# A change to a kernel

A Trainium2 kernel in raw Bass. Each change is traced through the code before it is run; then its result is given, and at the end why.

## The inputs

The reference program's inputs, by name, type and shape:

~~~text
x: float32 [2, 1024, 256]
ctx_1024: float32 [2, 77, 256]
L0_xattn_w_q: float32 [256, 256]
L0_xattn_w_k: float32 [256, 256]
L0_xattn_w_v: float32 [256, 256]
L0_xattn_w_o: float32 [256, 256]
L0_ffn_gate_w: float32 [8, 256]
L0_ffn_w1: float32 [8, 256, 256]
L0_ffn_w2: float32 [8, 256, 256]
L0_ffn_w3: float32 [8, 256, 256]
L0_ffn_sw1: float32 [256, 256]
L0_ffn_sw2: float32 [256, 256]
L0_ffn_sw3: float32 [256, 256]
L0_ffn_expert_bias: float32 [8]
~~~

## The kernel

This version passes the check below. Parts that the changes do not touch are left out, as marked.

~~~python
import numpy as np
import concourse.bass as bass
from concourse import mybir
F32 = mybir.dt.float32
F32R = mybir.dt.float32r
BF16 = mybir.dt.bfloat16
I32 = mybir.dt.int32
U32 = mybir.dt.uint32
ALU = mybir.AluOpType
ACT = mybir.ActivationFunctionType
AXX = mybir.AxisListType.X
P = 128
BATCH, SEQ, DIM = 2, 1024, 256
KEYS, HEADS = 77, 16
HD = DIM // HEADS
TOKENS = BATCH * SEQ
TILES = TOKENS // P
TILES_PER_BATCH = SEQ // P
KT = DIM // P
EXPERTS, TOPK = 8, 2
EPS = 1e-5
BANK = 512
HEADS_PER_BANK = 4
BANK_COLS = HEADS_PER_BANK * KEYS
HALF_COLS = HEADS * KEYS // 2
CHUNKS = -(-HEADS * KEYS // P)
PCOLS = CHUNKS * P
VHEADS = 3
VN = CHUNKS * VHEADS
HV = HD + 1
UP = 2 * DIM
EW = KT * UP + KT * DIM
REGION = TOKENS + P
ROW = DIM + 3
ID_EVEN, SCORE, ID_ODD = DIM, DIM + 1, DIM + 2
RESULTS = TOPK * TOKENS
TILES_B = TOPK * TOKENS // P + EXPERTS - 1
SPLIT_STEPS = 12
SPLIT = EXPERTS * EW // SPLIT_STEPS
SUM_BUFS = 4
LIST_BUFS = 4
FIRST, LAST = -2, TILES + 3
ROUTE_LINKS, ROUTE_SCORES = 10, 8
TABLE_COUNTS, TABLE_TILES = 2, 15
def head_base(c):
    return min(P * c // KEYS, HEADS - VHEADS)
def need(eng, semaphore, value):
    if not isinstance(value, int) or value > 0:
        eng.wait_ge(semaphore, value)
def live(known, shift):
    return known is None or 0 <= known + shift < TILES
def splitting(known):
    return known is None or 2 <= known < 2 + SPLIT_STEPS
def run_phase_a(eng, step):
    for i in range(FIRST, 4):
        step(i, i % 2, i, 0)
    for batch, (lo, hi) in enumerate(((4, TILES_PER_BATCH), (TILES_PER_BATCH, TILES - 2))):
        with eng.Fori(lo // 2, hi // 2) as turn:
            for par in range(2):
                step(turn * 2 + par, par, None, batch)
    for i in range(TILES - 2, LAST):
        step(i, i % 2, i, 1)
def run_phase_b(eng, step):
    for j in range(LIST_BUFS):
        step(j, j, j)
    with eng.Fori(1, (TILES_B - 3) // LIST_BUFS) as turn:
        for buf in range(LIST_BUFS):
            step(turn * LIST_BUFS + buf, buf, None)
    for j in range(TILES_B - 3, TILES_B):
        step(j, j % LIST_BUFS, j)
def cols(n, width=DIM):
    return bass.ds(n * width, width)
def v3(t, a):
    return t.rearrange("p (a b) -> p a b", a=a)
def layer_kernel(nc, x, ctxt, wqt, wkt, wvt, wot, gatet, bias, wffn, out):
    def sb(name, n, dt=F32):
        return nc.alloc_sbuf_tensor(name, [P, n], dt)
    lists = nc.dram_tensor("lists", [EXPERTS * REGION + P, ROW], F32, kind="Internal").ap()
    results = nc.dram_tensor("results", [RESULTS + 2 * P, DIM], F32, kind="Internal").ap()
    resid = sb("resid", TILES * DIM)
    wq, wk, wv, wo = (sb(n, KT * DIM) for n in ("wq", "wk", "wv", "wo"))
    gate_raw = sb("gate_raw", KT * EXPERTS)
    gate_hi = sb("gate_hi", KT * EXPERTS, F32R)
    gate_lo = sb("gate_lo", KT * EXPERTS, F32R)
    bias_b = sb("bias_b", EXPERTS)
    ctx_t = sb("ctx_t", KT * BATCH * 3 * KEYS)
    w_stage = sb("w_stage", 2 * SPLIT)
    w_hi = sb("w_hi", (EXPERTS + 1) * EW, F32R)
    w_lo = sb("w_lo", (EXPERTS + 1) * EW, F32R)
    k_raw = sb("k_raw", 2 * BATCH * KEYS)
    k_raw_hi = sb("k_raw_hi", 2 * BATCH * KEYS, F32R)
    k_raw_lo = sb("k_raw_lo", 2 * BATCH * KEYS, F32R)
# ... lines 93 to 97 left out
    val_mask = sb("val_mask", VN)
# ... lines 99 to 124 left out
    mask_bf, mask_sum = sb("mask_bf", EXPERTS, BF16), sb("mask_sum", EXPERTS, BF16)
    onehot, picked_r = sb("onehot", 2 * TOPK * EXPERTS), sb("picked_r", TOPK * EXPERTS)
    scores2, ranks2 = sb("scores2", TILES * TOPK), sb("ranks2", TOPK)
    dest_f, dest = sb("dest_f", TOPK), sb("dest", 2 * TOPK, I32)
    row_space = sb("row_space", LIST_BUFS * ROW)
    scaled = list_rows = row_space
    counts, counts_i = sb("counts", EXPERTS), sb("counts_i", EXPERTS, I32)
    over = sb("over", EXPERTS * TILES)
    n_tiles, end_tile, start_tile = (sb(n, EXPERTS) for n in ("n_tiles", "end_tile", "start_tile"))
    passed, passed_n = sb("passed", TILES_B * EXPERTS), sb("passed_n", TILES_B * EXPERTS)
    expert_f, before_f, row_f = (sb(n, TILES_B) for n in ("expert_f", "before_f", "row_f"))
    column_i, row_i = sb("column_i", TILES_B, I32), sb("row_i", TILES_B, I32)
    y_rows = sb("y_rows", 2 * DIM)
    meta = sb("meta", 2 * TILES_B)
    psum = nc.alloc_psum_tensor("psum", [P, 8 * BANK], F32)
    bank = [psum[:, n * BANK:(n + 1) * BANK] for n in range(8)]
    o_b, q_b, t_b, h_b = bank[4:8]
    hidden_b = (h_b, bank[0])
    score_view = (psum[:, 0:4 * BANK].rearrange("p (g c) -> p g c", g=4)[:, :, 0:BANK_COLS]
                  .rearrange("p g (h k) -> p g h k", k=KEYS))
    s = {name: nc.alloc_semaphore(name) for name in (
        "x0_in x_in ctx_in wk_in wq_in wv_in wo_in gate_in bias_in shared_in split_in0 split_in1 "
        "filled masked pads_done k_ps k_out k_low k_masked v_ps v_done gate_high gate_low "
        "shared_hi shared_lo split_hi split_lo "
        "ln1_step pow1 xn1 t1_ps t1_out q_ps q_high q_low s_ps maxed subbed exped pt_ps pt_out "
        "pv_ps inv_done normed ot_ps ot_out o_ps x1_done ln2_step pow2 xn2_done "
        "t2_ps x2_high x2_low h_ps tanh_h silu_done hid_done gate_ps tanh_g route_step scaled_done "
        "rank_ps rank_read scat0 scat1 ht_ps h_high h_low y_ps acc_done count_ps table_step dest_step pad_out "
        "b_in0 b_in1 b_in2 b_in3 b_t_ps b_x_high b_x_low b_h_ps b_silu b_hid b_ht_ps b_h_high b_h_low b_y_ps "
        "b_y b_meta b_out0 b_out1 c_in0 c_in1 c_in2 c_in3 c_first c_sum c_out").split()}
    split_in, scat = [s["split_in0"], s["split_in1"]], [s["scat0"], s["scat1"]]
    b_in, b_out = [s[f"b_in{n}"] for n in range(LIST_BUFS)], [s["b_out0"], s["b_out1"]]
    c_in = [s[f"c_in{n}"] for n in range(SUM_BUFS)]
    with nc.Block() as block:
        @block.sync
        def _(sp):
            sp.dma_start(ctx_t[:, :], ctxt).then_inc(s["ctx_in"], 16)
            sp.dma_start(wk[:, :], wkt).then_inc(s["wk_in"], 16)
            x_tiles = x.rearrange("(t p) d -> p t d", p=P)
            resid_tiles = resid[:, :].rearrange("p (t d) -> p t d", d=DIM)
            sp.dma_start(resid_tiles[:, 0:2, :], x_tiles[:, 0:2, :]).then_inc(s["x0_in"], 16)
            sp.dma_start(wv[:, :], wvt).then_inc(s["wv_in"], 16)
            sp.dma_start(wo[:, :], wot).then_inc(s["wo_in"], 16)
            for a in (2, 9):
                sp.dma_start(resid_tiles[:, a:a + 7, :], x_tiles[:, a:a + 7, :]).then_inc(s["x_in"], 16)
            sp.dma_start(w_stage[:, 0:EW], wffn[:, EXPERTS * EW:(EXPERTS + 1) * EW]).then_inc(s["shared_in"], 16)
            sp.wait_ge(s["shared_lo"], 1)
            for n in range(2):
                sp.dma_start(w_stage[:, n * SPLIT:(n + 1) * SPLIT],
                             wffn[:, n * SPLIT:(n + 1) * SPLIT]).then_inc(split_in[n], 16)
            with sp.Fori(0, SPLIT_STEPS // 2 - 1) as turn:
                for par in range(2):
                    sp.wait_ge(s["split_lo"], turn * 2 + par + 1)
                    sp.dma_start(w_stage[:, cols(par, SPLIT)],
                                 wffn[:, cols(turn * 2 + par + 2, SPLIT)]).then_inc(split_in[par], 16)
            sp.wait_ge(s["table_step"], TABLE_COUNTS)
            sp.wait_ge(s["pads_done"], 5)
            for e in range(EXPERTS):
                n_rows = sp.value_load(counts_i[0:1, e:e + 1], min_val=0, max_val=TOKENS)
                sp.dma_start(lists[bass.ds(n_rows + e * REGION, P), :], pad_rows[:, :]).then_inc(s["pad_out"], 16)
            sp.dma_start(lists[EXPERTS * REGION:, :], pad_rows[:, :]).then_inc(s["pad_out"], 16)
            sp.wait_ge(s["pad_out"], 16 * (EXPERTS + 1))
            for par in range(2):
                sp.wait_ge(scat[par], 16 * TOPK * (TILES // 2))
            sp.wait_ge(s["table_step"], TABLE_TILES)
            def load(j, buf, known):
                row = sp.value_load(row_i[0:1, bass.ds(j, 1)], min_val=0, max_val=EXPERTS * REGION)
                need(sp, s["b_t_ps"], j - LIST_BUFS + 1)
                need(sp, s["b_meta"], j - LIST_BUFS + 1)
                sp.dma_start(list_rows[:, cols(buf, ROW)], lists[bass.ds(row, P), :]).then_inc(b_in[buf], 16)
            run_phase_b(sp, load)
            for par in range(2):
                sp.wait_ge(b_out[par], 16 * ((TILES_B + 1 - par) // 2))
            token_rows = results[0:RESULTS, :].rearrange("(t k) d -> t (k d)", k=TOPK)
            for n in range(SUM_BUFS):
                sp.dma_start(sum_rows[:, cols(n, TOPK * DIM)], token_rows[cols(n, P), :]).then_inc(c_in[n], 16)
            with sp.Fori(1, TILES // SUM_BUFS) as turn:
                for n in range(SUM_BUFS):
                    t = turn * SUM_BUFS + n
                    sp.wait_ge(s["c_sum"], t - SUM_BUFS + 1)
                    sp.dma_start(sum_rows[:, cols(n, TOPK * DIM)], token_rows[cols(t, P), :]).then_inc(c_in[n], 16)
        @block.gpsimd
        def _(pool):
            fills = ((ident, 0.0), (head_of, 1.0), (val_mask, 1.0), (upper, 1.0), (ones, 1.0),
                     (minus_half, -0.5), (mask_sum, 0.0), (mask_bf, 0.0), (ones_e, 1.0))
            once = ((pad_rows, 0, ROW, 0.0), (xn2, DIM, DIM + 1, 1.0), (xn2, 2 * DIM + 1, 2 * DIM + 2, 1.0))
            for t, value in fills:
                pool.memset(t[:, :], value).then_inc(s["filled"], 1)
            pool.memset(probs[:, HEADS * KEYS:PCOLS], 0.0).then_inc(s["filled"], 1)
            for t, pitch, n in ((iota_e, 1, EXPERTS), (iota_m, P, TILES), (iota_j, 1, TILES_B)):
                pool.iota(t[:, :], pattern=[[pitch, n]], base=0, channel_multiplier=0,
                          allow_small_or_imprecise_dtypes=True).then_inc(s["filled"], 1)
            pool.wait_ge(s["filled"], 13)
            def cut(t, op, fill, base, pattern, per_partition):
                pool.affine_select(out=t, in_=t, compare_op=op, fill=fill, base=base, pattern=[pattern],
                                   channel_multiplier=per_partition).then_inc(s["masked"], 1)
            cut(ident[:, :], ALU.not_equal, 1.0, 0, [-1, P], 1)
            cut(head_of[:, :], ALU.is_ge, 0.0, 0, [-HD, 2 * HEADS_PER_BANK], 1)
            pool.wait_ge(s["masked"], 2)
            cut(head_of[:, :], ALU.is_ge, 0.0, HD - 1, [HD, 2 * HEADS_PER_BANK], -1)
            pool.wait_ge(s["masked"], 3)
            pool.tensor_tensor(head_mask[:, :], head_of[:, 0:HEADS_PER_BANK], head_of[:, HEADS_PER_BANK:],
                               ALU.add).then_inc(s["masked"], 1)
            for c in range(CHUNKS):
                cut(val_mask[:, cols(c, VHEADS)], ALU.is_ge, 0.0, P * c - KEYS * head_base(c),
                    [-KEYS, VHEADS], 1)
            pool.wait_ge(s["masked"], 4 + CHUNKS)
            for c in range(CHUNKS):
                cut(val_mask[:, cols(c, VHEADS)], ALU.is_ge, 0.0, KEYS * head_base(c) + KEYS - 1 - P * c,
                    [KEYS, VHEADS], -1)
            cut(upper[:, :], ALU.is_ge, 0.0, -1, [1, P], -1)
            for t, a, b, value in once:
                pool.memset(t[:, a:b], value).then_inc(s["pads_done"], 1)
            pool.wait_ge(s["pads_done"], 3)
            for a, extra in ((ID_EVEN, 0), (ID_ODD, P)):
                pool.iota(pad_rows[:, a:a + 1].bitcast(I32), pattern=[[0, 1]], base=RESULTS + extra,
                          channel_multiplier=1).then_inc(s["pads_done"], 1)
            pool.iota(ids[:, :], pattern=[[P * TOPK, TILES], [1, TOPK]], base=0,
                      channel_multiplier=TOPK).then_inc(s["pads_done"], 1)
            def scatter(par):
                for k in range(TOPK):
                    n = par * TOPK + k
                    pool.indirect_dma_start(
                        lists, bass.IndirectOffsetOnAxis(ap=dest[:, n:n + 1], axis=0),
                        scaled[:, cols(n, ROW)], None).then_inc(scat[par], 16)
            def step(i, par, known, _):
# ... lines 251 to 261 left out
                if known == -1:
                    pool.wait_ge(s["shared_hi"], 1)
                    pool.tensor_tensor(w_lo[:, cols(EXPERTS, EW)], w_stage[:, 0:EW],
                                       w_hi[:, cols(EXPERTS, EW)].bitcast(F32),
                                       ALU.subtract).then_inc(s["shared_lo"], 1)
                if splitting(known):
                    pool.wait_ge(s["split_hi"], i - 1)
                    pool.tensor_tensor(w_lo[:, cols(i - 2, SPLIT)], w_stage[:, cols(par, SPLIT)],
                                       w_hi[:, cols(i - 2, SPLIT)].bitcast(F32),
                                       ALU.subtract).then_inc(s["split_lo"], 1)
                if live(known, -2):
                    if known == 2:
                        pool.wait_ge(s["pads_done"], 6)
                    pool.wait_ge(s["route_step"], (i - 2) * ROUTE_LINKS + ROUTE_SCORES)
                    need(pool, scat[par], (i - 2 - par) * 8 * TOPK)
                    for k in range(TOPK):
# ... lines 278 to 281 left out
                        pool.tensor_tensor(scaled[:, a:a + DIM], xs[:, 0:DIM],
                                           score_k.to_broadcast([P, DIM]), ALU.mult).then_inc(s["scaled_done"], 1)
                        pool.tensor_tensor(scaled[:, a + SCORE:a + SCORE + 1], xs[:, DIM:DIM + 1],
                                           score_k, ALU.mult).then_inc(s["scaled_done"], 1)
                        id_k = ids[:, cols((i - 2) * TOPK + k, 1)]
                        pool.tensor_copy(scaled[:, a + ID_EVEN:a + ID_ODD + 1:2].bitcast(I32),
                                         id_k.to_broadcast([P, 2])).then_inc(s["scaled_done"], 1)
            run_phase_a(pool, step)
            for j in range(TILES_B):
                par = j % 2
                pool.wait_ge(s["b_y"], j + 1)
                index = meta[:, 2 * j + par:2 * j + par + 1].bitcast(I32)
                pool.indirect_dma_start(
                    results, bass.IndirectOffsetOnAxis(ap=index, axis=0),
                    y_rows[:, cols(par)], None).then_inc(b_out[par], 16)
        @block.scalar
        def _(act):
            act.dma_start(wq[:, :], wqt).then_inc(s["wq_in"], 16)
            act.dma_start(gate_raw[:, :], gatet).then_inc(s["gate_in"], 16)
            act.dma_start(bias_b[:, :], bias.partition_broadcast(P)).then_inc(s["bias_in"], 16)
            act.wait_ge(s["k_ps"], 1)
            act.activation(k_raw[:, :], h_b[:, 0:2 * BATCH * KEYS], ACT.Copy).then_inc(s["k_out"], 1)
            act.wait_ge(s["k_out"], 1)
            act.activation(k_raw_hi[:, :], k_raw[:, :], ACT.Copy).then_inc(s["k_out"], 1)
            act.wait_ge(s["gate_in"], 16)
            act.activation(gate_hi[:, :], gate_raw[:, :], ACT.Copy).then_inc(s["gate_high"], 1)
            def exponentials(i, g):
                act.wait_ge(s["subbed"], 2 * i + g + 1)
                part = probs[:, cols(g, HALF_COLS)]
                act.activation(part, part, ACT.Exp, scale=float(HD) ** -0.5).then_inc(s["exped"], 1)
            def step(i, par, known, _):
                if live(known, -1):
                    act.wait_ge(s["ot_ps"], i)
                    act.activation(attn_t[:, :], q_b[:, 0:DIM], ACT.Copy).then_inc(s["ot_out"], 1)
                if live(known, 1):
                    act.wait_ge(s["t1_ps"], i + 2)
                    act.activation(xn_t[:, :], q_b[:, 0:DIM], ACT.Copy).then_inc(s["t1_out"], 1)
                if live(known, -2):
                    act.wait_ge(s["t2_ps"], i - 1)
                    act.activation(x2_hi[:, 0:DIM], t_b[:, 0:DIM], ACT.Copy).then_inc(s["x2_high"], 1)
                if live(known, 1):
                    act.wait_ge(s["q_ps"], i + 2)
                    act.activation(q_hi[:, :], q_b[:, 0:DIM], ACT.Copy).then_inc(s["q_high"], 1)
                if live(known, 0):
                    exponentials(i, 0)
                if live(known, -2):
                    act.wait_ge(s["h_ps"], i - 1)
                    need(act, s["silu_done"], i - 2)
                    act.activation(act_s[:, :], h_b[:, 0:DIM], ACT.Tanh, scale=0.5).then_inc(s["tanh_h"], 1)
                if live(known, 0):
                    exponentials(i, 1)
                if live(known, -2):
                    act.wait_ge(s["gate_ps"], i - 1)
                    act.activation(th8[:, :], t_b[:, 0:EXPERTS], ACT.Tanh, scale=0.5).then_inc(s["tanh_g"], 1)
                if live(known, 0):
                    for g in range(3):
# ... lines 338 to 352 left out
            def x_high(j, par):
                act.wait_ge(s["b_t_ps"], j + 1)
                act.activation(x2_hi[:, cols(par)], q_b[:, 0:DIM], ACT.Copy).then_inc(s["b_x_high"], 1)
            def silu(j, par):
                act.wait_ge(s["b_h_ps"], j + 1)
                need(act, s["b_hid"], j)
                act.activation(act_s[:, :], hidden_b[par][:, 0:DIM], ACT.Silu).then_inc(s["b_silu"], 1)
            def step_b(j, buf, known):
                par = buf % 2
                act.wait_ge(s["b_ht_ps"], j + 1)
                act.activation(h_hi[:, :], t_b[:, 0:DIM], ACT.Copy).then_inc(s["b_h_high"], 1)
                if known is None or known + 3 < TILES_B:
                    x_high(j + 3, 1 - par)
# ... lines 366 to 383 left out
        def _(dve):
            tt, stt, ts = dve.tensor_tensor, dve.scalar_tensor_tensor, dve.tensor_scalar
            def chain(semaphore, before):
                count = [0]
                def link(ins, until=True):
                    count[0] += 1
                    ins.then_inc(semaphore, 1)
                    if until:
                        dve.wait_ge(semaphore, before + count[0])
                return link
            def values(b, source):
                dve.wait_ge(s["v_ps"], b + 1)
                view = v3(vals[:, cols(b, VN * HV)], VN)
                tt(view[:, :, 0:HD], v3(source[:, 0:VN * HD], VN),
                   val_mask[:, :].unsqueeze(2).to_broadcast([P, VN, HD]), ALU.mult).then_inc(s["v_done"], 1)
                dve.tensor_copy(view[:, :, HD:HV], val_mask[:, :].unsqueeze(2)).then_inc(s["v_done"], 1)
            dve.wait_ge(s["k_out"], 2)
            tt(k_raw_lo[:, :], k_raw[:, :], k_raw_hi[:, :].bitcast(F32), ALU.subtract).then_inc(s["k_low"], 1)
            dve.wait_ge(s["masked"], 4)
            dve.wait_ge(s["k_low"], 1)
            def keys(b):
                for half in range(2):
                    for raw, part in ((k_raw_hi, k_hi), (k_raw_lo, k_lo)):
                        tt(v3(part[:, cols(b * 2 + half, BANK_COLS)], HEADS_PER_BANK),
                           raw[:, cols(half * BATCH + b, KEYS)].bitcast(F32).unsqueeze(1)
                           .to_broadcast([P, HEADS_PER_BANK, KEYS]),
                           head_mask[:, :].unsqueeze(2).to_broadcast([P, HEADS_PER_BANK, KEYS]),
                           ALU.mult).then_inc(s["k_masked"], 1)
            def less_max(g):
                tt(probs[:, cols(g, HALF_COLS)].rearrange("p (b h k) -> p b h k", b=2, k=KEYS),
                   score_view[:, 2 * g:2 * g + 2, :, :],
                   v3(row_max[:, cols(g, HEADS // 2)], 2).unsqueeze(3)
                   .to_broadcast([P, 2, HEADS_PER_BANK, KEYS]), ALU.subtract).then_inc(s["subbed"], 1)
            def step(i, par, known, _):
                if live(known, -3):
# ... lines 419 to 421 left out
                    tt(v3(picked_r[:, :], TOPK), v3(onehot[:, cols(1 - par, TOPK * EXPERTS)], TOPK),
                       t_b[:, 0:EXPERTS].unsqueeze(1).to_broadcast([P, TOPK, EXPERTS]),
                       ALU.mult).then_inc(s["rank_read"], 1)
                if live(known, 0):
                    dve.wait_ge(s["s_ps"], i + 1)
                    dve.tensor_reduce(v3(row_max[:, :], 4), score_view, axis=AXX, op=ALU.max).then_inc(s["maxed"], 1)
                if live(known, -3):
                    dve.wait_ge(s["rank_read"], i - 2)
                    place(dve.tensor_reduce(ranks, v3(picked_r[:, :], TOPK), axis=AXX, op=ALU.add), until=False)
                if live(known, -2):
                    dve.wait_ge(s["x2_high"], i - 1)
                    tt(x2_lo[:, 0:DIM], t_b[:, 0:DIM], x2_hi[:, 0:DIM].bitcast(F32),
                       ALU.subtract).then_inc(s["x2_low"], 1)
                if live(known, 0):
                    dve.wait_ge(s["maxed"], i + 1)
# ... lines 437 to 500 left out
                if live(known, 2):
                    dve.wait_ge(s["pow1"], i + 3)
                    need(dve, s["t1_ps"], i + 2)
                    ts(xn[:, :], x0, mv1[:, 0:1], rstd1[:, :], ALU.subtract, ALU.mult).then_inc(s["xn1"], 1)
                if live(known, -2):
                    dve.wait_ge(s["route_step"], (i - 2) * ROUTE_LINKS + 4)
# ... lines 507 to 509 left out
                if live(known, 0):
                    dve.wait_ge(s["pv_ps"], i + 1)
                    o_heads = v3(o_b[:, 0:HEADS * HV], HEADS)
                    dve.reciprocal(row_inv[:, :].unsqueeze(2), o_heads[:, :, HD:HV]).then_inc(s["inv_done"], 1)
                if live(known, -2):
                    dve.wait_ge(s["route_step"], (i - 2) * ROUTE_LINKS + 6)
                    link(tt(v3(picked[:, :], TOPK), v3(hot, TOPK),
                            score[:, :].unsqueeze(1).to_broadcast([P, TOPK, EXPERTS]), ALU.mult), until=False)
                if live(known, 0):
                    dve.wait_ge(s["inv_done"], i + 1)
                    tt(v3(attn[:, :], HEADS), o_heads[:, :, 0:HD],
                       row_inv[:, :].unsqueeze(2).to_broadcast([P, HEADS, HD]), ALU.mult).then_inc(s["normed"], 1)
                if live(known, -2):
                    dve.wait_ge(s["route_step"], (i - 2) * ROUTE_LINKS + 7)
# ... lines 524 to 527 left out
                if live(known, -2):
                    dve.wait_ge(s["y_ps"], i - 1)
                    x2 = resid[:, cols(i - 2)]
                    tt(x2, x2, h_b[:, 0:DIM], ALU.add).then_inc(s["acc_done"], 1)
                    dve.wait_ge(s["route_step"], (i - 2) * ROUTE_LINKS + 9)
                    link(tt(mask_bf[:, :], hot0, hot1, ALU.add), until=False)
                if known == FIRST:
                    keys(0)
                    dve.wait_ge(s["masked"], 5 + 2 * CHUNKS)
                    values(0, t_b)
                    dve.wait_ge(s["gate_high"], 1)
                    tt(gate_lo[:, :], gate_raw[:, :], gate_hi[:, :].bitcast(F32), ALU.subtract).then_inc(s["gate_low"], 1)
                    dve.wait_ge(s["bias_in"], 16)
                    dve.wait_ge(s["filled"], 13)
                if known == 0:
                    keys(1)
                    values(1, h_b)
            run_phase_a(dve, step)
            link = chain(s["table_step"], 0)
            dve.wait_ge(s["count_ps"], 1)
            link(dve.tensor_copy(counts[:, :], t_b[:, 0:EXPERTS]))
            link(dve.tensor_copy(counts_i[:, :], counts[:, :]))
            link(tt(v3(over[:, :], EXPERTS), counts[:, :].unsqueeze(2).to_broadcast([P, EXPERTS, TILES]),
# ... lines 551 to 565 left out
            def x_low(j, par):
                dve.wait_ge(s["b_x_high"], j + 1)
                tt(x2_lo[:, cols(par)], q_b[:, 0:DIM], x2_hi[:, cols(par)].bitcast(F32),
                   ALU.subtract).then_inc(s["b_x_low"], 1)
            def keep_meta(j, buf):
                dve.wait_ge(s["b_t_ps"], j + 1)
                a = buf * ROW + (ID_EVEN, SCORE)[buf % 2]
                dve.tensor_copy(meta[:, cols(j, 2)].bitcast(I32),
                                list_rows[:, a:a + 2].bitcast(I32)).then_inc(s["b_meta"], 1)
            def hidden(j, par):
                dve.wait_ge(s["b_silu"], j + 1)
                need(dve, s["b_ht_ps"], j - 1)
                tt(hid[:, cols(par)], act_s[:, :], hidden_b[par][:, DIM:2 * DIM], ALU.mult).then_inc(s["b_hid"], 1)
            def step_b(j, buf, known):
                par = buf % 2
                dve.wait_ge(s["b_h_high"], j + 1)
                tt(h_lo[:, :], t_b[:, 0:DIM], h_hi[:, :].bitcast(F32), ALU.subtract).then_inc(s["b_h_low"], 1)
                if known is None or known + 3 < TILES_B:
                    x_low(j + 3, 1 - par)
                    keep_meta(j + 3, (buf + 3) % LIST_BUFS)
                if known is None or known + 2 < TILES_B:
                    hidden(j + 2, par)
# ... lines 588 to 593 left out
            with dve.Fori(0, TILES // SUM_BUFS) as turn:
                for n in range(SUM_BUFS):
                    t = turn * SUM_BUFS + n
                    acc, rows = resid[:, cols(t)], sum_rows[:, cols(n, TOPK * DIM)]
                    dve.wait_ge(c_in[n], turn * 16 + 16)
                    tt(acc, acc, rows[:, 0:DIM], ALU.add).then_inc(s["c_first"], 1)
                    dve.wait_ge(s["c_first"], t + 1)
                    tt(acc, acc, rows[:, DIM:], ALU.add).then_inc(s["c_sum"], 1)
        @block.tensor
        def _(pe):
            mm = pe.matmul
            def product(to, stationary, moving, start=True, stop=True):
                (ah, al), (bh, bl) = stationary, moving
                mm(to, ah, bl, start=start, stop=False)
                mm(to, al, bh, start=False, stop=False)
                return mm(to, ah, bh, start=False, stop=stop)
            def transposed(to, rows):
                for kt in range(KT):
                    last = pe.transpose(to[:, cols(kt, P)], rows[:, cols(kt, P)], ident[:, :])
                return last
            pe.wait_ge(s["ctx_in"], 16)
            pe.wait_ge(s["wk_in"], 16)
            for half in range(2):
                for kt in range(KT):
                    first_keys = (ctx_t[:, cols(kt, BATCH * 3 * KEYS)]
                                  .rearrange("p (b r) -> p b r", b=BATCH)[:, :, 0:KEYS])
                    last = mm(v3(h_b[:, cols(half, BATCH * KEYS)], BATCH),
                              wk[:, kt * DIM + half * P:kt * DIM + (half + 1) * P], first_keys,
                              start=kt == 0, stop=kt == KT - 1)
            last.then_inc(s["k_ps"], 1)
            def values(b, to):
                for c in range(CHUNKS):
                    for kt in range(KT):
                        a = (kt * BATCH + b) * 3 * KEYS + P * c % KEYS
                        w = kt * DIM + head_base(c) * HD
                        last = mm(to[:, cols(c, VHEADS * HD)], ctx_t[:, a:a + P],
                                  wv[:, w:w + VHEADS * HD], start=kt == 0, stop=kt == KT - 1)
                last.then_inc(s["v_ps"], 1)
            def scores(half, batch):
                for r in range(2):
                    rows = slice(64 * r, 64 * r + 64)
                    q = [t[rows, cols(half, P)] for t in (q_hi, q_lo)]
                    k = [t[rows, cols(batch * 2 + half, BANK_COLS)] for t in (k_hi, k_lo)]
                    last = product(bank[2 * half + r][:, 0:BANK_COLS], q, k)
                return last
            def step(i, par, known, batch):
                if live(known, 0):
                    if known == 0:
                        pe.wait_ge(s["k_masked"], 4)
                    if known is None and batch == 1:
                        pe.wait_ge(s["k_masked"], 8)
                    pe.wait_ge(s["q_low"], i + 1)
                    need(pe, s["pt_out"], 3 * i)
                    scores(0, batch)
                if live(known, -1):
                    pe.wait_ge(s["normed"], i)
                    transposed(q_b, attn).then_inc(s["ot_ps"], 1)
                if live(known, -3):
                    pe.wait_ge(s["route_step"], (i - 2) * ROUTE_LINKS)
                    mm(t_b[:, 0:EXPERTS], upper[:, :], mask_bf[:, :], start=True, stop=False)
                    mm(t_b[:, 0:EXPERTS], ones[:, :], mask_sum[:, :], start=False, stop=True).then_inc(s["rank_ps"], 1)
                if live(known, 0):
                    scores(1, batch).then_inc(s["s_ps"], 1)
                if live(known, 1):
                    if known == -1:
                        pe.wait_ge(s["masked"], 1)
                    pe.wait_ge(s["xn1"], i + 2)
                    need(pe, s["ot_out"], i)
                    transposed(q_b, xn).then_inc(s["t1_ps"], 1)
                if live(known, -2):
                    pe.wait_ge(s["xn2_done"], i - 1)
                    need(pe, s["rank_read"], i - 2)
                    transposed(t_b, xn2[:, cols(par, DIM + 1)]).then_inc(s["t2_ps"], 1)
                if live(known, -1):
                    if known == 1:
                        pe.wait_ge(s["wo_in"], 16)
                    pe.wait_ge(s["ot_out"], i)
                    for kt in range(KT):
                        last = mm(o_b[:, 0:DIM], attn_t[:, cols(kt, P)], wo[:, cols(kt)],
                                  start=kt == 0, stop=kt == KT - 1)
                    last.then_inc(s["o_ps"], 1)
                if live(known, 1):
                    if known == -1:
                        pe.wait_ge(s["wq_in"], 16)
                    pe.wait_ge(s["t1_out"], i + 2)
                    for half in range(2):
                        for kt in range(KT):
                            last = mm(q_b[:, cols(half, P)], wq[:, kt * DIM + half * P:kt * DIM + (half + 1) * P],
                                      xn_t[:, cols(kt, P)], start=kt == 0, stop=kt == KT - 1)
                    last.then_inc(s["q_ps"], 1)
                if live(known, -2):
                    if known == 2:
                        pe.wait_ge(s["shared_lo"], 1)
                        pe.wait_ge(s["gate_low"], 1)
                    pe.wait_ge(s["x2_low"], i - 1)
                    need(pe, s["acc_done"], i - 2)
                    for kt in range(KT):
                        w = EXPERTS * EW + kt * UP
                        last = product(h_b, [t[:, cols(kt, P)] for t in (x2_hi, x2_lo)],
                                       [t[:, w:w + UP] for t in (w_hi, w_lo)],
                                       start=kt == 0, stop=kt == KT - 1)
                    last.then_inc(s["h_ps"], 1)
                    for kt in range(KT):
                        last = product(t_b[:, 0:EXPERTS], [t[:, cols(kt, P)] for t in (x2_hi, x2_lo)],
                                       [t[:, cols(kt, EXPERTS)] for t in (gate_hi, gate_lo)],
                                       start=kt == 0, stop=kt == KT - 1)
                    last.then_inc(s["gate_ps"], 1)
                if live(known, 0):
                    if known == 0:
                        pe.wait_ge(s["filled"], 13)
                    for c in range(CHUNKS):
                        if c in (0, 4):
                            pe.wait_ge(s["exped"], 2 * i + 1 + c // 4)
                        last = pe.transpose(bank[c // 4][:, cols(c % 4, P)], probs[:, cols(c, P)], ident[:, :])
                        if c % 4 == 3 or c == CHUNKS - 1:
                            last.then_inc(s["pt_ps"], 1)
                if live(known, -2):
                    pe.wait_ge(s["hid_done"], i - 1)
                    pe.wait_ge(s["tanh_g"], i - 1)
                    transposed(t_b, hid).then_inc(s["ht_ps"], 1)
                if live(known, 0):
                    if known == 0:
                        pe.wait_ge(s["v_done"], 2)
                    if known is None and batch == 1:
                        pe.wait_ge(s["v_done"], 4)
                    need(pe, s["x1_done"], i)
                    for c in range(CHUNKS):
                        if c % 4 == 0:
                            pe.wait_ge(s["pt_out"], 3 * i + c // 4 + 1)
                        last = mm(o_b[:, head_base(c) * HV:(head_base(c) + VHEADS) * HV],
                                  probs_t[:, cols(c, P)], vals[:, cols(batch * CHUNKS + c, VHEADS * HV)],
                                  start=c == 0, stop=c == CHUNKS - 1, skip_group_check=True)
                    last.then_inc(s["pv_ps"], 1)
                if live(known, -2):
                    pe.wait_ge(s["h_low"], i - 1)
                    for kt in range(KT):
                        w = EXPERTS * EW + KT * UP + kt * DIM
                        last = product(h_b[:, 0:DIM], [t[:, cols(kt, P)] for t in (h_hi, h_lo)],
                                       [t[:, w:w + DIM] for t in (w_hi, w_lo)],
                                       start=kt == 0, stop=kt == KT - 1)
                    last.then_inc(s["y_ps"], 1)
                if known == FIRST:
                    pe.wait_ge(s["wv_in"], 16)
                    values(0, t_b)
                if known == 0:
                    pe.wait_ge(s["k_out"], 1)
                    values(1, h_b)
            run_phase_a(pe, step)
            pe.wait_ge(s["rank_read"], TILES)
            mm(t_b[:, 0:EXPERTS], ones[:, :], mask_sum[:, :], start=True, stop=False)
            mm(t_b[:, 0:EXPERTS], ones[:, :], mask_bf[:, :], start=False, stop=True).then_inc(s["count_ps"], 1)
            pe.wait_ge(s["split_lo"], SPLIT_STEPS)
            pe.wait_ge(s["table_step"], TABLE_TILES)
            def rows_transposed(j):
                need(pe, s["b_x_low"], j)
                pe.wait_ge(b_in[j % LIST_BUFS], 16 * (j // LIST_BUFS + 1))
                transposed(q_b, list_rows[:, cols(j % LIST_BUFS, ROW)]).then_inc(s["b_t_ps"], 1)
            def first_column(j):
                return pe.value_load(column_i[0:1, j:j + 1], min_val=0, max_val=(EXPERTS - 1) * EW)
            def gate_up(j, column):
                par = j % 2
                for kt in range(KT):
                    last = product(hidden_b[par], [t[:, par * DIM + kt * P:par * DIM + (kt + 1) * P] for t in (x2_hi, x2_lo)],
                                   [t[:, bass.ds(column + kt * UP, UP)] for t in (w_hi, w_lo)],
                                   start=kt == 0, stop=kt == KT - 1)
                last.then_inc(s["b_h_ps"], 1)
            rows_transposed(0)
            for j in range(2):
# ... lines 762 to 764 left out
            for j in range(TILES_B):
                pe.wait_ge(s["b_hid"], j + 1)
                transposed(t_b, hid[:, cols(j % 2)]).then_inc(s["b_ht_ps"], 1)
                if j + 3 < TILES_B:
                    rows_transposed(j + 3)
# ... lines 770 to 777 left out
                for kt in range(KT):
                    last = product(o_b[:, 0:DIM], [t[:, cols(kt, P)] for t in (h_hi, h_lo)],
                                   [t[:, bass.ds(column + KT * UP + kt * DIM, DIM)] for t in (w_hi, w_lo)],
                                   start=kt == 0, stop=kt == KT - 1)
                last.then_inc(s["b_y_ps"], 1)
_OUT = ((BATCH, SEQ, DIM), "float32")
def _partition_first(w_t):
    n = w_t.shape[-1]
    return np.ascontiguousarray(w_t.reshape(KT, P, n).transpose(1, 0, 2).reshape(P, KT * n))
def kernel(**inputs):
    import concourse.bacc as bacc
    from concourse.bass_utils import run_bass_kernel_spmd
    a = {k.removeprefix("L0_"): np.asarray(v) for k, v in inputs.items()}
    x = np.ascontiguousarray(a["x"].reshape(TOKENS, DIM))
    ctx = np.tile(a["ctx_1024"].transpose(2, 0, 1), (1, 1, 3)).reshape(DIM, BATCH * 3 * KEYS)
    def expert(w1, w3, w2):
        up = _partition_first(np.concatenate([w1.T, w3.T], axis=1))
        return np.concatenate([up, _partition_first(w2.T)], axis=1)
    experts = [expert(a["ffn_w1"][e], a["ffn_w3"][e], a["ffn_w2"][e]) for e in range(EXPERTS)]
    shared = expert(a["ffn_sw1"], a["ffn_sw3"], a["ffn_sw2"])
    arrays = {
# ... lines 799 to 809 left out
    args = [nc.dram_tensor(n, v.shape, mybir.dt.from_np(v.dtype), kind="ExternalInput").ap()
            for n, v in arrays.items()]
    out = nc.dram_tensor("out_x", (TOKENS, DIM), mybir.dt.from_np(np.dtype(_OUT[1])), kind="ExternalOutput").ap()
# ... lines 813 to 816 left out
~~~

## The check

Each version is built for the chip and then run in the instruction-level simulator with its race detector on. The run must end, and the outputs must be finite and agree with the reference within bounds. A version can fail by a data race, a semaphore race, a deadlock, NaN or inf, wrong values, a read of memory that it has not written, or a refusal by the build. The simulator fills memory that was never written with NaN and refuses most reads of bytes that still belong to an earlier tile.

## Change 1, to the kernel above

~~~diff
--- before.py
+++ after.py
@@ -76,6 +76,7 @@
     def sb(name, n, dt=F32):
         return nc.alloc_sbuf_tensor(name, [P, n], dt)
     lists = nc.dram_tensor("lists", [EXPERTS * REGION + P, ROW], F32, kind="Internal").ap()
+    value_rows = nc.dram_tensor("value_rows", [BATCH, HEADS * KEYS, HD], F32, kind="Internal").ap()
     results = nc.dram_tensor("results", [RESULTS + 2 * P, DIM], F32, kind="Internal").ap()
     resid = sb("resid", TILES * DIM)
     wq, wk, wv, wo = (sb(n, KT * DIM) for n in ("wq", "wk", "wv", "wo"))
@@ -83,7 +84,7 @@
     gate_hi = sb("gate_hi", KT * EXPERTS, F32R)
     gate_lo = sb("gate_lo", KT * EXPERTS, F32R)
     bias_b = sb("bias_b", EXPERTS)
-    ctx_t = sb("ctx_t", KT * BATCH * 3 * KEYS)
+    ctx_t = sb("ctx_t", KT * BATCH * KEYS)
     w_stage = sb("w_stage", 2 * SPLIT)
     w_hi = sb("w_hi", (EXPERTS + 1) * EW, F32R)
     w_lo = sb("w_lo", (EXPERTS + 1) * EW, F32R)
@@ -128,6 +129,8 @@
     dest_f, dest = sb("dest_f", TOPK), sb("dest", 2 * TOPK, I32)
     row_space = sb("row_space", LIST_BUFS * ROW)
     scaled = list_rows = row_space
+    v_raw = row_space[0:KEYS, 0:BATCH * DIM]
+    v_rows = row_space[:, BATCH * DIM:BATCH * DIM + BATCH * CHUNKS * HD]
     counts, counts_i = sb("counts", EXPERTS), sb("counts_i", EXPERTS, I32)
     over = sb("over", EXPERTS * TILES)
     n_tiles, end_tile, start_tile = (sb(n, EXPERTS) for n in ("n_tiles", "end_tile", "start_tile"))
@@ -144,7 +147,7 @@
                   .rearrange("p g (h k) -> p g h k", k=KEYS))
     s = {name: nc.alloc_semaphore(name) for name in (
         "x0_in x_in ctx_in wk_in wq_in wv_in wo_in gate_in bias_in shared_in split_in0 split_in1 "
-        "filled masked pads_done k_ps k_out k_low k_masked v_ps v_done gate_high gate_low "
+        "filled masked pads_done k_ps k_out k_low k_masked v_ps v_out v_stored v_in0 v_in1 v_done gate_high gate_low "
         "shared_hi shared_lo split_hi split_lo "
         "ln1_step pow1 xn1 t1_ps t1_out q_ps q_high q_low s_ps maxed subbed exped pt_ps pt_out "
         "pv_ps inv_done normed ot_ps ot_out o_ps x1_done ln2_step pow2 xn2_done "
@@ -158,16 +161,23 @@
     with nc.Block() as block:
         @block.sync
         def _(sp):
-            sp.dma_start(ctx_t[:, :], ctxt).then_inc(s["ctx_in"], 16)
-            sp.dma_start(wk[:, :], wkt).then_inc(s["wk_in"], 16)
             x_tiles = x.rearrange("(t p) d -> p t d", p=P)
             resid_tiles = resid[:, :].rearrange("p (t d) -> p t d", d=DIM)
+            sp.dma_start(wk[:, :], wkt).then_inc(s["wk_in"], 16)
             sp.dma_start(resid_tiles[:, 0:2, :], x_tiles[:, 0:2, :]).then_inc(s["x0_in"], 16)
             sp.dma_start(wv[:, :], wvt).then_inc(s["wv_in"], 16)
             sp.dma_start(wo[:, :], wot).then_inc(s["wo_in"], 16)
             for a in (2, 9):
                 sp.dma_start(resid_tiles[:, a:a + 7, :], x_tiles[:, a:a + 7, :]).then_inc(s["x_in"], 16)
             sp.dma_start(w_stage[:, 0:EW], wffn[:, EXPERTS * EW:(EXPERTS + 1) * EW]).then_inc(s["shared_in"], 16)
+            sp.wait_ge(s["v_stored"], 16)
+            sp.wait_ge(s["filled"], 14)
+            full, rest = divmod(HEADS * KEYS, P)
+            for b in range(BATCH):
+                to = v3(v_rows[:, cols(b, CHUNKS * HD)], CHUNKS)
+                sp.dma_start(to[:, 0:full, :], value_rows[b, 0:full * P, :]
+                             .rearrange("(c p) d -> p c d", p=P)).then_inc(s[f"v_in{b}"], 16)
+                sp.dma_start(to[0:rest, full, :], value_rows[b, full * P:, :]).then_inc(s[f"v_in{b}"], 16)
             sp.wait_ge(s["shared_lo"], 1)
             for n in range(2):
                 sp.dma_start(w_stage[:, n * SPLIT:(n + 1) * SPLIT],
@@ -211,10 +221,11 @@
             for t, value in fills:
                 pool.memset(t[:, :], value).then_inc(s["filled"], 1)
             pool.memset(probs[:, HEADS * KEYS:PCOLS], 0.0).then_inc(s["filled"], 1)
+            pool.memset(v_rows, 0.0).then_inc(s["filled"], 1)
             for t, pitch, n in ((iota_e, 1, EXPERTS), (iota_m, P, TILES), (iota_j, 1, TILES_B)):
                 pool.iota(t[:, :], pattern=[[pitch, n]], base=0, channel_multiplier=0,
                           allow_small_or_imprecise_dtypes=True).then_inc(s["filled"], 1)
-            pool.wait_ge(s["filled"], 13)
+            pool.wait_ge(s["filled"], 14)
             def cut(t, op, fill, base, pattern, per_partition):
                 pool.affine_select(out=t, in_=t, compare_op=op, fill=fill, base=base, pattern=[pattern],
                                    channel_multiplier=per_partition).then_inc(s["masked"], 1)
@@ -296,6 +307,7 @@
                     y_rows[:, cols(par)], None).then_inc(b_out[par], 16)
         @block.scalar
         def _(act):
+            act.dma_start(ctx_t[:, :], ctxt).then_inc(s["ctx_in"], 16)
             act.dma_start(wq[:, :], wqt).then_inc(s["wq_in"], 16)
             act.dma_start(gate_raw[:, :], gatet).then_inc(s["gate_in"], 16)
             act.dma_start(bias_b[:, :], bias.partition_broadcast(P)).then_inc(s["bias_in"], 16)
@@ -303,6 +315,11 @@
             act.activation(k_raw[:, :], h_b[:, 0:2 * BATCH * KEYS], ACT.Copy).then_inc(s["k_out"], 1)
             act.wait_ge(s["k_out"], 1)
             act.activation(k_raw_hi[:, :], k_raw[:, :], ACT.Copy).then_inc(s["k_out"], 1)
+            act.wait_ge(s["v_ps"], 1)
+            act.activation(v_raw, bank[0][0:KEYS, 0:BATCH * DIM], ACT.Copy).then_inc(s["v_out"], 1)
+            act.wait_ge(s["v_out"], 1)
+            act.dma_start(value_rows.rearrange("b (h k) d -> k b h d", k=KEYS),
+                          v_raw.rearrange("k (b h d) -> k b h d", b=BATCH, d=HD)).then_inc(s["v_stored"], 16)
             act.wait_ge(s["gate_in"], 16)
             act.activation(gate_hi[:, :], gate_raw[:, :], ACT.Copy).then_inc(s["gate_high"], 1)
             def exponentials(i, g):
@@ -391,16 +408,14 @@
                     if until:
                         dve.wait_ge(semaphore, before + count[0])
                 return link
-            def values(b, source):
-                dve.wait_ge(s["v_ps"], b + 1)
+            def values(b):
+                dve.wait_ge(s[f"v_in{b}"], 32)
                 view = v3(vals[:, cols(b, VN * HV)], VN)
-                tt(view[:, :, 0:HD], v3(source[:, 0:VN * HD], VN),
-                   val_mask[:, :].unsqueeze(2).to_broadcast([P, VN, HD]), ALU.mult).then_inc(s["v_done"], 1)
+                rows = v3(v_rows[:, cols(b, CHUNKS * HD)], CHUNKS)
+                for h in range(VHEADS):
+                    tt(view[:, h::VHEADS, 0:HD], rows, val_mask[:, h::VHEADS].unsqueeze(2)
+                       .to_broadcast([P, CHUNKS, HD]), ALU.mult).then_inc(s["v_done"], 1)
                 dve.tensor_copy(view[:, :, HD:HV], val_mask[:, :].unsqueeze(2)).then_inc(s["v_done"], 1)
-            dve.wait_ge(s["k_out"], 2)
-            tt(k_raw_lo[:, :], k_raw[:, :], k_raw_hi[:, :].bitcast(F32), ALU.subtract).then_inc(s["k_low"], 1)
-            dve.wait_ge(s["masked"], 4)
-            dve.wait_ge(s["k_low"], 1)
             def keys(b):
                 for half in range(2):
                     for raw, part in ((k_raw_hi, k_hi), (k_raw_lo, k_lo)):
@@ -532,16 +547,21 @@
                     dve.wait_ge(s["route_step"], (i - 2) * ROUTE_LINKS + 9)
                     link(tt(mask_bf[:, :], hot0, hot1, ALU.add), until=False)
                 if known == FIRST:
+                    dve.wait_ge(s["k_out"], 2)
+                    tt(k_raw_lo[:, :], k_raw[:, :], k_raw_hi[:, :].bitcast(F32), ALU.subtract).then_inc(s["k_low"], 1)
+                    dve.wait_ge(s["masked"], 4)
+                    dve.wait_ge(s["k_low"], 1)
                     keys(0)
-                    dve.wait_ge(s["masked"], 5 + 2 * CHUNKS)
-                    values(0, t_b)
                     dve.wait_ge(s["gate_high"], 1)
                     tt(gate_lo[:, :], gate_raw[:, :], gate_hi[:, :].bitcast(F32), ALU.subtract).then_inc(s["gate_low"], 1)
                     dve.wait_ge(s["bias_in"], 16)
-                    dve.wait_ge(s["filled"], 13)
+                    dve.wait_ge(s["filled"], 14)
+                if known == -1:
+                    dve.wait_ge(s["masked"], 5 + 2 * CHUNKS)
+                    values(0)
                 if known == 0:
                     keys(1)
-                    values(1, h_b)
+                    values(1)
             run_phase_a(dve, step)
             link = chain(s["table_step"], 0)
             dve.wait_ge(s["count_ps"], 1)
@@ -615,19 +635,16 @@
             pe.wait_ge(s["wk_in"], 16)
             for half in range(2):
                 for kt in range(KT):
-                    first_keys = (ctx_t[:, cols(kt, BATCH * 3 * KEYS)]
-                                  .rearrange("p (b r) -> p b r", b=BATCH)[:, :, 0:KEYS])
-                    last = mm(v3(h_b[:, cols(half, BATCH * KEYS)], BATCH),
-                              wk[:, kt * DIM + half * P:kt * DIM + (half + 1) * P], first_keys,
-                              start=kt == 0, stop=kt == KT - 1)
+                    last = mm(h_b[:, cols(half, BATCH * KEYS)],
+                              wk[:, kt * DIM + half * P:kt * DIM + (half + 1) * P],
+                              ctx_t[:, cols(kt, BATCH * KEYS)], start=kt == 0, stop=kt == KT - 1)
             last.then_inc(s["k_ps"], 1)
-            def values(b, to):
-                for c in range(CHUNKS):
+            def values():
+                pe.wait_ge(s["wv_in"], 16)
+                for b in range(BATCH):
                     for kt in range(KT):
-                        a = (kt * BATCH + b) * 3 * KEYS + P * c % KEYS
-                        w = kt * DIM + head_base(c) * HD
-                        last = mm(to[:, cols(c, VHEADS * HD)], ctx_t[:, a:a + P],
-                                  wv[:, w:w + VHEADS * HD], start=kt == 0, stop=kt == KT - 1)
+                        last = mm(bank[0][0:KEYS, cols(b)], ctx_t[:, cols(kt * BATCH + b, KEYS)],
+                                  wv[:, cols(kt)], start=kt == 0, stop=kt == KT - 1)
                 last.then_inc(s["v_ps"], 1)
             def scores(half, batch):
                 for r in range(2):
@@ -640,6 +657,7 @@
                 if live(known, 0):
                     if known == 0:
                         pe.wait_ge(s["k_masked"], 4)
+                        pe.wait_ge(s["v_out"], 1)
                     if known is None and batch == 1:
                         pe.wait_ge(s["k_masked"], 8)
                     pe.wait_ge(s["q_low"], i + 1)
@@ -700,7 +718,7 @@
                     last.then_inc(s["gate_ps"], 1)
                 if live(known, 0):
                     if known == 0:
-                        pe.wait_ge(s["filled"], 13)
+                        pe.wait_ge(s["filled"], 14)
                     for c in range(CHUNKS):
                         if c in (0, 4):
                             pe.wait_ge(s["exped"], 2 * i + 1 + c // 4)
@@ -713,9 +731,9 @@
                     transposed(t_b, hid).then_inc(s["ht_ps"], 1)
                 if live(known, 0):
                     if known == 0:
-                        pe.wait_ge(s["v_done"], 2)
+                        pe.wait_ge(s["v_done"], VHEADS + 1)
                     if known is None and batch == 1:
-                        pe.wait_ge(s["v_done"], 4)
+                        pe.wait_ge(s["v_done"], 2 * (VHEADS + 1))
                     need(pe, s["x1_done"], i)
                     for c in range(CHUNKS):
                         if c % 4 == 0:
@@ -732,12 +750,7 @@
                                        [t[:, w:w + DIM] for t in (w_hi, w_lo)],
                                        start=kt == 0, stop=kt == KT - 1)
                     last.then_inc(s["y_ps"], 1)
-                if known == FIRST:
-                    pe.wait_ge(s["wv_in"], 16)
-                    values(0, t_b)
-                if known == 0:
-                    pe.wait_ge(s["k_out"], 1)
-                    values(1, h_b)
+            values()
             run_phase_a(pe, step)
             pe.wait_ge(s["rank_read"], TILES)
             mm(t_b[:, 0:EXPERTS], ones[:, :], mask_sum[:, :], start=True, stop=False)
@@ -789,7 +802,7 @@
     from concourse.bass_utils import run_bass_kernel_spmd
     a = {k.removeprefix("L0_"): np.asarray(v) for k, v in inputs.items()}
     x = np.ascontiguousarray(a["x"].reshape(TOKENS, DIM))
-    ctx = np.tile(a["ctx_1024"].transpose(2, 0, 1), (1, 1, 3)).reshape(DIM, BATCH * 3 * KEYS)
+    ctx = a["ctx_1024"].transpose(2, 0, 1).reshape(DIM, BATCH * KEYS)
     def expert(w1, w3, w2):
         up = _partition_first(np.concatenate([w1.T, w3.T], axis=1))
         return np.concatenate([up, _partition_first(w2.T)], axis=1)
~~~

### Trace

1. Hunks in diff order.
 - New DRAM tensor `value_rows` [2, 1232, 16].
 - `ctx_t` shrinks from 924 to 308 columns.
 - `v_raw` and `v_rows` become views of `row_space`.
 - New semaphores: `v_out`, `v_stored`, `v_in0`, `v_in1`.
 - SP: the ctx load leaves; two waits and four loads into `v_rows` are added.
 - Pool: a memset of `v_rows`; `filled` becomes 14.
 - ACT: the ctx load, a copy of bank 0 into `v_raw`, and a store to `value_rows`.
 - DVE: `values(b)` reads `v_rows`; the `k_low` block moves into FIRST; `values(0)` moves to step -1; counts change.
 - PE: K matmul without the view; `values()` writes bank 0 before phase A; waits on `v_out`, 14, and `v_done` 4 and 8; the old values calls and the `k_out` wait go.
 - Host: ctx is no longer tiled.

2. Sizes. CHUNKS = ceil(1232/128) = 10. `row_space` has 4*259 = 1036 columns. `v_raw` takes columns 0..511 on 77 partitions, and `v_rows` takes 512..831. The two are disjoint and in bounds. SBUF use falls by 616 columns, so space closes.

3. K projection. `ctx_t[:, cols(kt, BATCH * KEYS)]` is [128,154] in order b, key. Output columns half*154 + b*77 match `raw[:, cols(half * BATCH + b, KEYS)]`. The host array is (256, 154). The line that passes it as `ctxt` is left out; the declared width KT*154 = 308 agrees with a partition-first form, as the old 924 did.

4. V projection. Output `bank[0][0:KEYS, cols(b)]` is [77,256], with stationary [128,77] and moving [128,256]. Both batches fill one 512-column bank. Does the second group's start damage the first? The Trainium skill's PSUM page says that such a start clears only the written-bits of the bank, not data. Batch 0's two matmuls are finished by then, so its sums stay. All 77x512 elements that ACT reads are written, and `v_ps` is on the last matmul.

5. ACT. `act.wait_ge(s["v_ps"], 1)`, then the copy, then `v_out`, then a wait on it before the store is issued. The store's source is k, b, h, d with 16 contiguous elements. On the DRAM side the strides are k 16, b 19712, h 1232, d 1. Since 16*1232 = 19712, b and h merge into one dim of 32, leaving three dims. It covers 77*32 = 2464 rows, all of `value_rows`. An ACT-issued DMA without cast is legal. Its roughly 2464 descriptors over 11 engines stay far below 65,535.

6. SP loads. `full, rest` = 9, 80. The first load goes to [128,9,16] from rows 0..1151; the second to [80,16] from rows 1152..1231. Is the zero fill of `v_rows` ordered ahead of them? `filled` rises by 9 + 1 + 1 + 3 = 14, and SP waits for 14, which needs every increment. `v_stored` at 16 comes from one DMA, so the DRAM data has landed. Each `v_in` semaphore gets two DMAs and its only printed wait is 32, the full total; no partial count is consumed.

7. DVE data. `rows[p, c]` holds flat row 128c+p, which is head (128c+p)//77 and key (128c+p)%77. `value_rows[b, h*77+k]` holds V[k, h*16..]. Slot h of chunk c has mask 1 only where that head equals head_base(c)+h, so the product equals the old one there. For c = 0, p = 100: head 1, key 23, slot 1. For c = 9: base 13, row 1231 is head 15, slot 2; partitions 80..127 are zero, not NaN, thanks to the memset. `h::VHEADS` of 30 gives 10 entries for each h; for h = 1 the span of 29 rounds up, as `ID_EVEN:ID_ODD + 1:2` already does for a span of 3.

8. Counts. Each `values` call gives 3 + 1 = 4 increments. PE waits for 4 at i = 0 and for 8 in the batch-1 loop, matching calls 0 and 1. `masked` totals 4 + 10 + 10 + 1 = 25 = 5 + 2*CHUNKS, waited for before `values(0)`.

9. Reuse of bank 0. The first later writer is `scores(0, 0)` at i = 0, which now waits on `v_out`, ordering it behind ACT's read. In `h_b`, the K result is read by ACT before `k_out`. The removed PE wait on `k_out` guarded the old `values(1, h_b)`. The next PE write to `h_b` is at i = 2. Does anything still order it? `v_out` at i = 0 comes from an ACT instruction after ACT's own `wait_ge(s["k_out"], 1)`, and `k_masked` 4 also follows from it. Closed.

10. Reuse of `row_space`. Pool writes `scaled` first at i = 2, columns 0..517, and at i = 3 columns 518..1035. `v_raw` is read by the store, and that reaches Pool as `v_stored`, SP, `v_in0`, DVE, `route_step`. `v_rows` batch 1 is read by `values(1)` at the end of DVE step 0. Pool waits for `route_step` 8, incremented by DVE instructions of step 2. No `v_done` 8 is awaited there, so order rests on DVE's queue, which the Trainium skill calls strict FIFO, and on later results completing after earlier ones. The old `h_b` read by `values(1)` was protected from PE's write at i = 2 in the same way, through `x2_low`. The chain is also long: tile 0's routing follows many DVE instructions with self-waits. The later `list_rows` loads lie far behind this.

11. Moved DVE block. `k_out`, `masked` 4 and `k_low` are now waited for after the tile-0 LN1 work in FIRST. Does that work need a Pool constant? Printed lines show `xn1` waiting on `pow1` and using `mv1`, `rstd1`; the statistics lines are left out and cannot be judged. No printed read of a filled constant precedes the `filled` 14 wait. `keys(0)` still sits behind all three waits.

12. Deadlock test. PE prologue needs ctx (ACT), wk and wv (SP), all issued before any blocking wait there. ACT needs `k_ps` and `v_ps`, both given by the prologue. SP blocks on `v_stored` after issuing x, wo and the shared weights; it needs only ACT and Pool's fills. DVE step -2 gives `xn1` before needing `gate_high`, which follows the store issue on ACT. DVE step -1 blocks on `v_in0`, which needs nothing from DVE. PE at i = 0 then finds `v_done` 4. Split loads come after, and `shared_lo` depends on `shared_in`, issued earlier. There is no cycle.

13. Weighing. No printed line shows a failure. The riskiest new access is the alias of `v_rows` with `scaled`, closed by `pool.wait_ge(s["route_step"], (i - 2) * ROUTE_LINKS + ROUTE_SCORES)` behind DVE's in-order `values(1)`. Some risk remains in the omitted LN1 lines and in the builder's treatment of the rearranged store. The forecast is a pass.

Verdict before the run: it passes the check (chance of passing: 86 in 100).

### Result

The version passed the check.

## Why change 1 passed

A near version failed with a semaphore race:

~~~text
SemaphoreRace: DVE (I-1737) waits for semaphore $122 v_in >= 32, which can be met by SP (I-61) (incremented it to 16), SP (I-62) (incremented it to 32) and also by SP (I-63) (incremented it to 48), SP (I-64) (incremented it to 64): on hardware the wait may pass after either.
~~~

From that version to this one:

~~~diff
--- before.py
+++ after.py
@@ -148,5 +148,5 @@
     s = {name: nc.alloc_semaphore(name) for name in (
         "x0_in x_in ctx_in wk_in wq_in wv_in wo_in gate_in bias_in shared_in split_in0 split_in1 "
-        "filled masked pads_done k_ps k_out k_low k_masked v_ps v_out v_stored v_in v_done gate_high gate_low "
+        "filled masked pads_done k_ps k_out k_low k_masked v_ps v_out v_stored v_in0 v_in1 v_done gate_high gate_low "
         "shared_hi shared_lo split_hi split_lo "
         "ln1_step pow1 xn1 t1_ps t1_out q_ps q_high q_low s_ps maxed subbed exped pt_ps pt_out "
@@ -177,6 +177,6 @@
                 to = v3(v_rows[:, cols(b, CHUNKS * HD)], CHUNKS)
                 sp.dma_start(to[:, 0:full, :], value_rows[b, 0:full * P, :]
-                             .rearrange("(c p) d -> p c d", p=P)).then_inc(s["v_in"], 16)
-                sp.dma_start(to[0:rest, full, :], value_rows[b, full * P:, :]).then_inc(s["v_in"], 16)
+                             .rearrange("(c p) d -> p c d", p=P)).then_inc(s[f"v_in{b}"], 16)
+                sp.dma_start(to[0:rest, full, :], value_rows[b, full * P:, :]).then_inc(s[f"v_in{b}"], 16)
             sp.wait_ge(s["shared_lo"], 1)
             for n in range(2):
@@ -410,5 +410,5 @@
                 return link
             def values(b):
-                dve.wait_ge(s["v_in"], 32 * (b + 1))
+                dve.wait_ge(s[f"v_in{b}"], 32)
                 view = v3(vals[:, cols(b, VN * HV)], VN)
                 rows = v3(v_rows[:, cols(b, CHUNKS * HD)], CHUNKS)
~~~

The place most easily broken is how DVE learns that the `v_rows` loads have landed. SP issues four loads with no wait between them, two for each batch. Each posts 16 through `.then_inc(s[f"v_in{b}"], 16)`, so `v_in0` and `v_in1` each end at 32. `values(b)` waits with `dve.wait_ge(s[f"v_in{b}"], 32)`. That is the full total of a semaphore no other load touches, so the wait can pass only when both loads of its batch have landed.

The near version put all four loads on `v_in` and waited for `32 * (b + 1)`. Its message names the wait for 32 and the increments to 16 and 32 by I-61 and I-62, but also those to 48 and 64 by I-63 and I-64. Batch 1's loads could supply part of batch 0's 32, and `values(0)` could read rows not yet landed. The rule comes from the message. The Trainium skill's DMA page agrees: up to 16 engines finish independently, so a later DMA's early completions can fill an earlier one's count when both share a semaphore. What stale rows would do to the output was not run.

The zero fill is ordered ahead of the loads by `sp.wait_ge(s["filled"], 14)`, and the DRAM rows by `sp.wait_ge(s["v_stored"], 16)`.

On a chip. No chip run of this version is shown, and a pass in the simulator leaves that open.

The trace in hindsight. The forecast was right. Step 6 decided it: two DMAs for each `v_in` semaphore, a single wait at 32, and no partial count consumed. That is exactly the property the near version lacked. The recounts hold: `filled` 14, `masked` 25, `v_done` 4 and 8, 2464 runs over 11 engines.
Step 11 rested on left-out LN1 lines, and step 3 on the left-out line that passes `ctxt`. The result settles both for the simulator, along with step 13's doubt about the rearranged store. Step 10's alias of `v_rows` with `scaled`, ranked the riskiest, also passed the race detector. The trace did not rank the semaphore split as the riskiest place, though it closed it.

To carry over. When a change adds several DMA loads that are in flight together and waited for in groups, check that each group has its own semaphore and that the wait counts every increment of that semaphore that is ordered neither after the wait nor after the increments it counts, because a wait for part of a shared count can be met by another group's load that is ordered after neither.
